# A change to a kernel

A Trainium2 kernel in raw Bass. Each change is traced through the code before it is run; then its result is given, and at the end why.

## The inputs

The reference program's inputs, by name, type and shape:

~~~text
x: float32 [32, 32, 512]
ctx_768: float32 [32, 257, 384]
mask_BxS2_bf1: bool [32, 257]
L0_xattn_Wq: float32 [512, 512]
L0_xattn_Wk: float32 [384, 512]
L0_xattn_Wv: float32 [384, 512]
L0_xattn_Wo: float32 [512, 512]
L0_attn_Wq: float32 [512, 512]
L0_attn_Wk: float32 [512, 512]
L0_attn_Wv: float32 [512, 512]
L0_attn_Wo: float32 [512, 512]
L0_attn_bo: float32 [512]
L0_ffn_n1_w: float32 [512]
L0_ffn_qkv_w: float32 [1536, 512]
L0_ffn_o_w: float32 [512, 512]
L0_ffn_n2_w: float32 [512]
L0_ffn_gate_w: float32 [8, 512]
L0_ffn_up_w: float32 [2048, 512]
L0_ffn_down_w: float32 [512, 2048]
~~~

## The kernel

This version passes the check below. Parts that the changes do not touch are left out, as marked.

~~~python
from contextlib import ExitStack
import concourse.bass as bass
from concourse import mybir
F32 = mybir.dt.float32
F32R = mybir.dt.float32r
U8 = mybir.dt.uint8
ALU = mybir.AluOpType
ACT = mybir.ActivationFunctionType
AX = mybir.AxisListType
P = 128
D = 512
KC = D // P
CC = 3
HD = 32
SEQ = 32
NB = 32
KEYS = 257
MAIN = KEYS - 1
PAIRS = NB // 2
TILES = NB * SEQ // P
HALVES = 2
HT = TILES // HALVES
HALF = HT * P
# ... lines 24 to 31 left out
CREDIT = 1
UNITS = ["x_wo", "a_v", "a_k", "a_q", "a_wo", "f_v", "f_k", "f_q", "f_wo",
         "up0", "up1", "down0", "down1", "up2", "up3", "down2", "down3"]
NU = len(UNITS)
RING = 3
# ... lines 37 to 39 left out
USE_UP = (36, 44)
USES = 52 // 2
FREES = 36 // 2
class Chain:
    def __init__(self, eng, sem):
        self.eng, self.sem, self.base, self.n = eng, sem, 0, 0
    def step(self, ins):
        ins.then_inc(self.sem, 1)
        self.n += 1
    def wait(self):
        self.eng.wait_ge(self.sem, self.base + self.n)
    def enter(self, i, per):
        self.before, self.per = self.base + self.n, per
# ... lines 53 to 56 left out
def wait(eng, sem, value):
    if not isinstance(value, int) or value > 0:
        eng.wait_ge(sem, value)
def stand_alone(eng, passed):
    eng.sem_inc(passed, 1)
def product(pe, out, left, right, first, last):
    pe.matmul(out, left[0], right[0], start=first, stop=False)
    pe.matmul(out, left[0], right[1], start=False, stop=False)
    return pe.matmul(out, left[1], right[0], start=False, stop=last)
class Shared:
    def __init__(self, nc, stack):
        self.raw = stack.enter_context(nc.sbuf_tensor("raw", [P, KC, D], F32))
        self.heads_raw = stack.enter_context(nc.sbuf_tensor("heads_raw", [P, KC, HALF], F32R))
        self.gate_raw = stack.enter_context(nc.sbuf_tensor("gate_raw", [P, KC, NE], F32))
        self.gate_s = [stack.enter_context(nc.sbuf_tensor(f"gate_{part}", [P, KC, P], F32R)) for part in ("hi", "lo")]
        self.rows = [stack.enter_context(nc.sbuf_tensor(name, [P, D], F32)) for name in ("n1_all", "n2_all", "bo_all")]
# ... lines 73 to 83 left out
def build(nc, x, ctx_main, ctx_last, mask, wq, wk, wv, units, gate, n1, n2, bo, out):
    heads_dram = nc.dram_tensor("heads_scratch", (PAIRS, P, 256), F32, kind="Internal").ap()
    vlast_dram = nc.dram_tensor("vlast_scratch", (NB, 4, P), F32, kind="Internal").ap()
    with ExitStack() as stack:
        banks = {}
        for name in ("proj0", "proj1", "tr0", "tr1", "s0", "s1", "o0", "o1"):
            banks[name] = stack.enter_context(nc.psum_tensor(name, [P, 512], F32))
# ... lines 91 to 95 left out
def cross_attention(nc, banks, ident, shared, x, ctx_main, ctx_last, mask, wq, wk, wv,
# ... lines 97 to 99 left out
    with ExitStack() as stack:
        def sb(name, shape, dt=F32):
            return stack.enter_context(nc.sbuf_tensor(name, shape, dt))
        def sem(name):
            return stack.enter_context(nc.semaphore(name))
        def split_pair(name, shape):
# ... lines 106 to 112 stand in the diff
        last_raw = sb("ctx_last_raw", [P, CC, NB])
        last_s = split_pair("ctx_last", [P, CC, P])
# ... lines 115 to 120 left out
        mask_bias = [sb(f"mask_bias{i}", [P, 2, KEYS]) for i in range(2)]
        k_t = [sb(f"k_t{i}", [P, KC, 2, 258]) for i in range(2)]
        v_sb = [sb(f"v_sb{i}", [P, 2, 2, D]) for i in range(2)]
        probs = sb("probs", [P, 2, KC, KEYS])
# ... lines 125 to 130 left out
        q_diag = sb("q_diag", [P, 4 * 4, P])
        stats = sb("stats", [P, 6])
        mean_var = sb("mean_var", [P, 2])
# ... lines 134 to 162 left out
        s_full, s_read = sem("s_full"), sem("s_read")
        bias_ready, exp_done = sem("bias_ready"), sem("exp_done")
        pt_full = [sem(f"pt_full{i}") for i in range(2)]
        pt_done = [sem(f"pt_done{i}") for i in range(2)]
# ... lines 167 to 229 left out
        def _(pool):
            chain = Chain(pool, pool_step)
# ... lines 232 to 238 stand in the diff
                                   ).then_inc(mask_ready, 1)
                wait(pool, v_full[1], 2 * q - 2 + CREDIT)
# ... lines 241 to 243 left out
                chain.step(pool.tensor_scalar(hi[:], ctx_raw[par][:], 1.0, None, ALU.mult))
                chain.wait()
                pool.tensor_tensor(lo[:], ctx_raw[par][:], hi[:].bitcast(F32), ALU.subtract
                                   ).then_inc(ctx_ready, 1)
            def root(t):
# ... lines 249 to 251 left out
                chain.wait()
# ... lines 253 to 257 left out
            chain.wait()
# ... lines 259 to 282 left out
        def _(act):
# ... lines 284 to 288 left out
            def copy_v(t, par, j):
                q = 2 * t + par
                act.wait_ge(v_full[0], 2 * q + j + 1)
                act.activation(v_sb[par][:, j, 0, :], proj[0][:], ACT.Copy).then_inc(v_done[0], 1)
            def exps(t, par, b):
                q = 2 * t + par
                act.wait_ge(bias_ready, 2 * q + b + 1)
                for g in range(KC):
                    last = act.activation(probs[:, b, g, :], probs[:, b, g, :], ACT.Exp,
                                          bias=exp_bias[:, b, g:g + 1], scale=SCALE,
                                          accum_out=denom[:, b, g:g + 1])
                last.then_inc(exp_done, 1)
# ... lines 301 to 308 left out
            def copy_q(t):
                act.wait_ge(qt_full, t + 1)
                for a in (0, 1):
                    rows = slice(32 * a, 32 * a + 32)
                    last = act.activation(q_diag[rows, :, rows],
                                          tr[0][rows, :].rearrange("p (n i) -> p n i", i=SEQ), ACT.Copy)
                last.then_inc(q_diag_ready, 1)
# ... lines 316 to 329 left out
            copy_q(0)
            copy_v(0, 0, 0)
            copy_v(0, 0, 1)
            act.wait_ge(shared.const_in, 64)
            act.wait_ge(gate_step, 2)
# ... lines 335 to 342 stand in the diff
                copy_v(t, 1, 0)
                copy_v(t, 1, 1)
# ... lines 345 to 353 stand in the diff
                copy_pt(t, 1, 1)
                copy_v(t + 1, 0, 0)
                copy_v(t + 1, 0, 1)
            even_pair(TILES - 1)
            exps(TILES - 1, 1, 0)
            exps(TILES - 1, 1, 1)
# ... lines 360 to 362 left out
        def _(dve):
            chain = Chain(dve, dve_step)
            def copy_k(t, par, j):
                q = 2 * t + par
                dve.wait_ge(k_full[1], 2 * q + j + 1)
                dve.tensor_copy(k_t[par][:, 2 * j + 1, :, 0:MAIN],
                                proj[1][:].rearrange("p (b n) -> p b n", b=2)).then_inc(k_done[1], 1)
# ... lines 370 to 373 left out
            def copy_v(t, par, j):
                q = 2 * t + par
                dve.wait_ge(v_full[1], 2 * q + j + 1 + CREDIT)
                dve.tensor_copy(v_sb[par][:, j, 1, :], proj[1][:]).then_inc(v_done[1], 1)
            def mask_max(t, par):
                q = 2 * t + par
                dve.wait_ge(mask_ready, q + 1)
                for b in range(2):
                    for g in range(KC):
# ... lines 383 to 392 stand in the diff
                q = 2 * t + par
                dve.wait_ge(pt_full[1], 2 * q + b + 1)
                dve.tensor_copy(probs_t[:, b, 1].rearrange("p g n -> p (g n)"), tr[1][:]).then_inc(pt_done[1], 1)
            def norm_stats(t):
                dve.wait_ge(x_in, 16 * t + 16)
                chain.step(dve.bn_stats(stats[:], x_raw[:]))
                chain.wait()
                stand_alone(dve, passed_dve)
                dve.bn_aggr(mean_var[:], stats[:]).then_inc(var_ready, 1)
# ... lines 402 to 405 left out
            def low_xt(t):
                dve.wait_ge(xt_hi, t + 1)
                dve.tensor_tensor(x_t[1][:].rearrange("p c n -> p (c n)"), tr[0][:],
                                  x_t[0][:].rearrange("p c n -> p (c n)").bitcast(F32), ALU.subtract
                                  ).then_inc(xt_lo, 1)
            def copy_q_rows(t):
                dve.wait_ge(q_full, t + 1)
                dve.tensor_copy(q_sb[:], tr[1][:]).then_inc(q_copied, 1)
            def copy_q(t):
                dve.wait_ge(qt_full, t + 1)
                for a in (2, 3):
                    rows = slice(32 * a, 32 * a + 32)
                    last = dve.tensor_copy(q_diag[rows, :, rows],
                                           tr[0][rows, :].rearrange("p (n i) -> p n i", i=SEQ))
                last.then_inc(q_diag_ready, 1)
            def finish_heads(t, par):
# ... lines 422 to 427 left out
                chain.wait()
# ... lines 429 to 438 left out
                chain.step(dve.tensor_tensor(heads[:], heads[:], r_denom[:].unsqueeze(2).to_broadcast([P, 8, HD]), ALU.mult))
                chain.wait()
                dve.wait_ge(heads_out[par], 16 * t + CREDIT)
# ... lines 442 to 450 stand in the diff
                dve.tensor_tensor(parts[1][:, :, 0:cols], raw[:], parts[0][:, :, 0:cols].bitcast(F32), ALU.subtract
                                  ).then_inc(w_lo, 1)
# ... lines 453 to 487 left out
            with dve.Fori(0, TILES - 1) as t:
                chain.base = chain.before + 7 * t
                even_pair(t, True)
                mask_max(t, 1)
# ... lines 492 to 500 stand in the diff
                finish_heads(t, 1)
                copy_v(t + 1, 0, 1)
# ... lines 503 to 506 left out
            copy_pt(TILES - 1, 1, 1)
# ... lines 508 to 518 stand in the diff
                        else:
                            pe.wait_ge(k_done[bank], 2 * q + 1)
                        for c in range(CC):
                            last = product(pe, proj[bank][:], [w[:, c, g * P:(g + 1) * P] for w in wk_s],
                                           [s[:, c, :] for s in ctx_s[par]], c == 0, c == CC - 1)
                        last.then_inc(k_full[bank], 1)
            def values(t, par, bs=(0, 1)):
                q = 2 * t + par
                for b in bs:
                    for bank in range(2):
                        if b == 0:
                            pe.wait_ge(k_done[bank], 2 * q + 2)
                        else:
                            pe.wait_ge(v_done[bank], 2 * q + 1)
                        at = slice(MAIN * b + P * bank, MAIN * b + P * bank + P)
                        for c in range(CC):
                            last = product(pe, proj[bank][:], [s[:, c, at] for s in ctx_s[par]],
                                           [w[:, c, :] for w in wv_s], c == 0, c == CC - 1)
                        last.then_inc(v_full[bank], 1)
            def scores(t, par):
                q = 2 * t + par
                for bank in range(2):
                    pe.wait_ge(k_done[bank], 2 * q + 2)
                pe.wait_ge(k_last_ready, q + 1)
                pe.wait_ge(q_diag_ready, 2 * t + 2)
# ... lines 544 to 560 stand in the diff
                last.then_inc(q_full, 1)
            def transpose_q(t):
                pe.wait_ge(q_copied, t + 1)
                for g in range(KC):
                    last = pe.transpose(tr[0][:, g * P:(g + 1) * P], q_sb[:, g * P:(g + 1) * P], ident[:])
# ... lines 566 to 571 stand in the diff
                        pe.wait_ge(pt_done[c], 2 * q + b + CREDIT)
                        for g in range(KC):
                            last = pe.transpose(tr[c][:, g * P:(g + 1) * P], probs[:, b, g, c * P:(c + 1) * P], ident[:])
                        last.then_inc(pt_full[c], 1)
            def attend(t, par):
                q = 2 * t + par
                for bank in range(2):
                    pe.wait_ge(v_done[bank], 2 * q + 2)
                pe.wait_ge(pv_read, q + CREDIT)
                for b in range(2):
                    for c in range(2):
                        pe.wait_ge(pt_done[c], 2 * q + b + 1 + CREDIT)
# ... lines 584 to 588 left out
            for free in (pt_done[0], pt_done[1], pv_read):
                pe.sem_inc(free, CREDIT)
# ... lines 591 to 598 left out
            for c in range(CC):
                last = product(pe, proj[1][:], [s[:, c, :] for s in last_s], [w[:, c, :] for w in wv_s],
                               c == 0, c == CC - 1)
            last.then_inc(last_v_full, 1)
# ... lines 603 to 617 stand in the diff
                values(t, 1, (1,))
# ... lines 619 to 629 stand in the diff
                attend(t, 1)
                values(t + 1, 0, (1,))
# ... lines 632 to 635 left out
def rest_of_layer(nc, banks, ident, shared, x, heads_dram, units, out):
    x_halves = x.rearrange("(h t p) d -> h p t d", h=HALVES, p=P)
    out_halves = out.rearrange("(h t p) d -> h p t d", h=HALVES, p=P)
    with ExitStack() as stack:
        def sb(name, shape, dt=F32):
            return stack.enter_context(nc.sbuf_tensor(name, shape, dt))
        def sem(name):
            return stack.enter_context(nc.semaphore(name))
        def split_pair(name, shape):
            return sb(name + "_hi", shape, F32R), sb(name + "_lo", shape, F32R)
        proj = [banks["proj0"], banks["proj1"]]
        tr = [banks["tr0"], banks["tr1"]]
        score_bank = [banks["s0"], banks["s1"]]
# ... lines 649 to 652 left out
        unit_s = [split_pair(f"unit{i}", [P, KC, D]) for i in range(RING)]
        res = sb("res", [P, HT, D])
        y = sb("y", [P, HT, D])
        heads_s = split_pair("heads_s", [P, KC, HALF])
        xt_s = sb("xt_s_hi", [P, KC, HALF], F32R), shared.heads_raw
# ... lines 658 to 669 left out
        n1_all, n2_all, bo_all = shared.rows
        minus_half = sb("c_minus_half", [P, 1])
        stats = sb("c_stats", [P, HT, 6])
        mean_var = sb("c_mean_var", [P, HT, 2])
# ... lines 674 to 689 left out
        p_full = [sem(f"p_full{i}") for i in range(2)]
        p_free = [sem(f"p_free{i}") for i in range(2)]
        t_full = [sem(f"t_full{i}") for i in range(2)]
        t_hi, x_hat_ready = sem("t_hi"), sem("c_x_hat_ready")
        t_free = [sem(f"t_free{i}") for i in range(2)]
# ... lines 695 to 700 left out
        y_ready, square_ready, rms_ready = sem("y_ready"), sem("square_ready"), sem("rms_ready")
# ... lines 702 to 709 left out
        def unit_used(u, h):
            if u < 0:
                return ((down_half, 2 * h + CREDIT), (down_full, 8 * h + CREDIT), (p_full[1], USES * h + CREDIT))[u + RING]
            last_use = {0: 3, 1: 7, 2: 14, 3: 15, 4: 19, 5: 23, 6: 30, 7: 31, 8: 35, 9: 39, 10: 43, 13: 47, 14: 51}
            if u in last_use:
                return proj_full(last_use[u], h)
            if u in (11, 15):
                return down_half, 2 * h + (1 if u == 11 else 2) + CREDIT
            return down_full, 8 * h + (4 if u == 12 else 8) + CREDIT
# ... lines 719 to 721 left out
        def _(sp):
            def load_unit(h, u):
                for v in range(2):
# ... lines 725 to 731 stand in the diff
                stand_alone(sp, passed_sp)
                sp.dma_start(out_halves[bass.ds(h, 1), :, t, :].rearrange("o p d -> (o p) d"), y[:, t, :]
                             ).then_inc(stored, 16)
            def load_x(h, t):
                sp.dma_start(res[:, t, :], x_halves[bass.ds(h, 1), :, t, :].rearrange("o p d -> (o p) d")
# ... lines 737 to 742 stand in the diff
                sp.wait_ge(p_full[1], USES * (h + 1) + CREDIT)
# ... lines 744 to 749 stand in the diff
            half(HALVES - 1)
            for t in range(HT):
                store(HALVES - 1, t)
            sp.wait_ge(stored, 16 * HT * HALVES + CREDIT)
        @block.gpsimd
        def _(pool):
            chain = Chain(pool, pool_step)
            def low_unit(h, u, vs=(0, 1)):
                hi, lo = unit_s[u % RING]
                for v in vs:
                    pool.wait_ge(unit_hi, 2 * (NU * h + u) + v + 1)
                    stand_alone(pool, passed_pool)
                    at = slice(2 * v, 2 * v + 2)
                    pool.tensor_tensor(lo[:, at, :], unit_raw[v], hi[:, at, :].bitcast(F32), ALU.subtract
                                       ).then_inc(unit_ready, 1)
            def root_var(h, stage, t):
                pool.wait_ge(var_ready, 8 * h + 4 * stage + t + 1)
                stand_alone(pool, passed_pool)
                chain.step(pool.tensor_scalar(root_in[:, 0, t:t + 1], mean_var[:, t, 1:2], LN_EPS, None, ALU.add))
                chain.wait()
                pool.tensor_tensor(rstd[:, 0, t:t + 1], root_in[:, 0, t:t + 1], minus_half[:], ALU.pow
                                   ).then_inc(rstd_ready, 1)
            def root_square(h, stage, t):
                pool.wait_ge(square_ready, 8 * h + 4 * (stage - 1) + t + 1 + CREDIT)
                stand_alone(pool, passed_pool)
                chain.step(pool.tensor_scalar(root_in[:, 1, t:t + 1], square_sum[:, t:t + 1], 1.0 / D, RMS_EPS,
                                              ALU.mult, ALU.add))
                chain.wait()
                pool.tensor_tensor(rstd[:, 1, t:t + 1], root_in[:, 1, t:t + 1], minus_half[:], ALU.pow
                                   ).then_inc(rms_ready, 1)
            chain.step(pool.memset(minus_half[:], -0.5))
# ... lines 781 to 783 left out
            chain.enter(0, per)
# ... lines 785 to 820 stand in the diff
            def high_xt(h, stage, t):
                n = 4 * stage + t
                act.wait_ge(t_full[n % 2], 6 * h + n // 2 + 1)
                act.activation(xt_s[0][:, :, t * P:(t + 1) * P],
                               tr[n % 2][:].rearrange("p (c n) -> p c n", c=KC), ACT.Copy).then_inc(t_hi, 1)
            def copy_v(h, layer, t):
                n = USE_V[layer] + t
                act.wait_ge(*proj_full(n, h))
                act.activation(v_tok[:, t, :], proj[n % 2][:], ACT.Copy).then_inc(p_free[n % 2], 1)
# ... lines 830 to 836 left out
            def copy_q(h, layer, m):
                act.wait_ge(*proj_full(USE_KQ[layer] + 2 * m + 1, h))
                act.activation(q_t[m % 2][:], proj[1][:], ACT.Copy).then_inc(p_free[1], 1)
# ... lines 840 to 852 left out
            def square(h, stage, t):
                if stage == 1:
                    act.wait_ge(y_ready, 4 * h + t + 1)
                else:
                    act.wait_ge(p_free[t % 2], FREES * h + (USE_WO[2] + t) // 2 + 1 + CREDIT)
                act.wait_ge(square_ready, 8 * h + 4 * (stage - 1) + t + CREDIT)
# ... lines 859 to 879 stand in the diff
                act.wait_ge(heads_in, 16 * h + 16)
# ... lines 881 to 883 left out
                high_unit(h, 1)
# ... lines 885 to 892 stand in the diff
                copy_v(h, 0, 2)
                copy_v(h, 0, 3)
                high_unit(h, 4)
                act.wait_ge(kdiag_ready, 2)
# ... lines 897 to 904 stand in the diff
                high_xt(h, 1, 2)
                high_unit(h, 7)
                copy_v(h, 1, 1)
                high_xt(h, 1, 3)
                copy_v(h, 1, 2)
                copy_v(h, 1, 3)
                high_unit(h, 8)
# ... lines 912 to 919 stand in the diff
                high_xt(h, 2, 3)
                act.wait_ge(gate_full, h + 1)
                act.activation(logits[:], gate_bank[0:NE, :], ACT.Copy).then_inc(logits_ready, 1)
                high_unit(h, 11)
# ... lines 924 to 945 left out
        def _(dve):
            chain = Chain(dve, dve_step)
            def low_xt(h, stage, t):
                n = 4 * stage + t
                at = slice(t * P, (t + 1) * P)
                dve.wait_ge(t_hi, 12 * h + n + 1)
                dve.tensor_tensor(xt_s[1][:, :, at], tr[n % 2][:].rearrange("p (c n) -> p c n", c=KC),
                                  xt_s[0][:, :, at].bitcast(F32), ALU.subtract).then_inc(t_free[n % 2], 1)
            def low_raw_heads(h, t):
                dve.wait_ge(heads_hi, 9 * h + 1)
                at = slice(t * P, (t + 1) * P)
                dve.tensor_tensor(heads_s[1][:, :, at].rearrange("p g (n i) -> p g n i", i=SEQ),
                                  heads_raw.rearrange("p (n g i) -> p g n i", g=4, i=SEQ)[:, :, 4 * t:4 * t + 4],
                                  heads_s[0][:, :, at].rearrange("p g (n i) -> p g n i", i=SEQ).bitcast(F32),
                                  ALU.subtract).then_inc(heads_lo, 1)
# ... lines 961 to 965 left out
            def add_res(h, stage, t):
                n = USE_WO[stage] + t
                row = y[:, t, :] if stage == 2 else res[:, t, :]
                dve.wait_ge(*proj_full(n, h))
                if stage == 0:
                    dve.wait_ge(x_in[t], 16 * h + 16)
                dve.tensor_tensor(row, proj[n % 2][:], row, ALU.add).then_inc(p_free[n % 2], 1)
                if stage < 2:
                    dve.wait_ge(p_free[n % 2], FREES * h + n // 2 + 1 + CREDIT)
                    chain.step(dve.bn_stats(stats[:, t, :], row))
                    chain.wait()
                    stand_alone(dve, passed_dve)
                    dve.bn_aggr(mean_var[:, t, :], stats[:, t, :]).then_inc(var_ready, 1)
            def layer_norm(h, stage, t):
                dve.wait_ge(rstd_ready, 8 * h + 4 * stage + t + 1)
# ... lines 981 to 987 stand in the diff
            def rms_norm(h, stage, t):
                dve.wait_ge(rms_ready, 8 * h + 4 * (stage - 1) + t + 1)
                dve.scalar_tensor_tensor(x_hat[t % 2][:], y[:, t, :], rstd[:, 1, t:t + 1],
                                         (n1_all if stage == 1 else n2_all)[:], ALU.mult, ALU.mult
                                         ).then_inc(x_hat_ready, 1)
            def softmax(h, layer, m):
                n = 4 * layer + m
                bank = score_bank[n % 2][:].rearrange("p (n j) -> p n j", j=SEQ)
                dve.wait_ge(sc_full[n % 2], 4 * h + n // 2 + 1)
                if layer == 1:
                    chain.step(dve.tensor_tensor(masked[:], bank, causal[:].unsqueeze(1).to_broadcast([P, 16, SEQ]), ALU.add))
                    chain.wait()
                    bank = masked[:]
                chain.step(dve.tensor_reduce(row_max[:], bank, AX.X, ALU.max))
                chain.wait()
                dve.tensor_tensor(pr[:], bank, row_max[:].unsqueeze(2).to_broadcast([P, 16, SEQ]), ALU.subtract
                                  ).then_inc(shifted, 1)
            def softmax_end(h, layer, m):
# ... lines 1006 to 1008 left out
                chain.wait()
                if layer == 0:
                    chain.step(dve.tensor_scalar(den[:], den[:], DEN_EPS, None, ALU.add))
                    chain.wait()
                chain.step(dve.reciprocal(r_den[:], den[:]))
                chain.wait()
                chain.step(dve.tensor_tensor(pr[:], pr[:], r_den[:].unsqueeze(2).to_broadcast([P, 16, SEQ]), ALU.mult))
                chain.wait()
# ... lines 1017 to 1023 left out
            def attention(h, layer):
                for m in range(KC):
                    softmax(h, layer, m)
# ... lines 1027 to 1032 stand in the diff
            def gate_top(h):
                dve.wait_ge(gate_t_full, h + 1)
                stand_alone(dve, passed_dve)
                for t in range(HT):
                    chain.step(dve.max(top[:, t, :], gate_t_bank[:, t * NE:(t + 1) * NE]))
                chain.wait()
                chain.step(dve.tensor_copy(g_small[:, 0, :], top[:, :, 0]))
                chain.wait()
                dve.tensor_tensor(top[:], top[:], g_small[:, 0, :].unsqueeze(2).to_broadcast([P, HT, NE]),
                                  ALU.subtract).then_inc(top_ready, 1)
            def gate_weight(h):
# ... lines 1044 to 1046 left out
                chain.wait()
                chain.step(dve.reciprocal(g_small[:, 3, :], g_small[:, 1, :]))
                chain.wait()
                chain.step(dve.tensor_tensor(g_small[:, 2, :], g_small[:, 2, :], g_small[:, 3, :], ALU.mult))
                chain.wait()
                chain.step(dve.tensor_scalar(g_small[:, 4, :], g_small[:, 2, :], TOPK_EPS, None, ALU.add))
                chain.wait()
                chain.step(dve.reciprocal(g_small[:, 3, :], g_small[:, 4, :]))
                chain.wait()
# ... lines 1056 to 1067 left out
            def add_down(h, f, t):
                dve.wait_ge(down_full, 8 * h + 4 * f + t + 1 + CREDIT)
                dve.scalar_tensor_tensor(y[:, t, :], down_bank[t][:], weight[:, t:t + 1], y[:, t, :],
                                         ALU.mult, ALU.add).then_inc(down_read, 1)
# ... lines 1072 to 1074 left out
            chain.enter(0, per)
            with dve.Fori(0, HALVES) as h:
# ... lines 1077 to 1090 stand in the diff
                attention(h, 0)
                chain.wait()
                add_res(h, 1, 0)
                add_res(h, 1, 1)
                dve.wait_ge(stored, 16 * HT * h + CREDIT)
                layer_norm(h, 1, 0)
# ... lines 1097 to 1120 stand in the diff
                    for j in range(9):
                        if j < 8:
# ... lines 1123 to 1128 left out
                    for t in range(HT):
                        add_down(h, f, t)
                        if f == 1:
                            dve.wait_ge(down_read, 8 * h + 4 * f + t + 1 + CREDIT)
                            dve.tensor_tensor(y[:, t, :], y[:, t, :], res[:, t, :], ALU.add).then_inc(final, 1)
            chain.leave(HALVES)
        @block.tensor
        def _(pe):
            def project(h, stage, t, cs=range(KC)):
                n = USE_WO[stage] + t
                u = (0, 4, 8)[stage]
                if stage == 0:
                    if t == 0:
                        pe.wait_ge(silu_ready, 16 * h + CREDIT)
                    pe.wait_ge(heads_lo, 12 * h + t + 1)
                if cs[0] == 0:
                    pe.wait_ge(*proj_free(n, h))
                for c in cs:
                    if t == 0 and c % 2 == 0:
                        pe.wait_ge(unit_ready, 2 * (NU * h + u) + c // 2 + 1)
                    if t == 0 and stage:
                        pe.wait_ge(heads_lo, 12 * h + HT + 4 * (stage - 1) + c + 1)
                    last = product(pe, proj[n % 2][:], [s[:, c, t * P:(t + 1) * P] for s in heads_s],
                                   [s[:, c, :] for s in unit_s[u % RING]], c == 0, c == KC - 1)
                if c == KC - 1:
                    last.then_inc(p_full[n % 2], 1)
            def transpose_x(h, stage, t):
                n = 4 * stage + t
                pe.wait_ge(x_hat_ready, 12 * h + n + 1)
                pe.wait_ge(t_free[n % 2], 6 * h + n // 2 + CREDIT)
                for c in range(KC):
                    last = pe.transpose(tr[n % 2][:, c * P:(c + 1) * P], x_hat[n % 2][:, c * P:(c + 1) * P], ident[:])
                last.then_inc(t_full[n % 2], 1)
            def values(h, layer, t):
                n = USE_V[layer] + t
                u = (1, 5)[layer]
                if t == 0:
                    pe.wait_ge(unit_ready, 2 * NU * h + 2 * u + 2)
                pe.wait_ge(t_free[t % 2], 6 * h + (4 * layer + t) // 2 + 1 + CREDIT)
                pe.wait_ge(*proj_free(n, h))
                for c in range(KC):
# ... lines 1170 to 1176 stand in the diff
                if k < 2:
# ... lines 1178 to 1187 stand in the diff
                features(h, (3, 7)[layer], USE_KQ[layer] + 2 * m + 1, m)
            def scores(h, layer, m):
# ... lines 1190 to 1245 left out
            def gate_transpose(h):
                pe.wait_ge(logits_ready, h + 1)
                stand_alone(pe, passed_pe)
                for t in range(HT):
                    last = pe.transpose(gate_t_bank[:, t * NE:(t + 1) * NE], logits[:, t * P:(t + 1) * P],
                                        ident[0:NE, 0:NE])
                last.then_inc(gate_t_full, 1)
            def down(h, f):
                for d in range(2):
                    u = (11, 15)[f] + d
                    pe.wait_ge(unit_ready, 2 * NU * h + 2 * u + 2)
                    pe.wait_ge(h_lo, 16 * h + 8 * f + 4 * d + 4)
                    for t in range(HT):
# ... lines 1259 to 1271 left out
                        elif t == HT - 1:
                            last.then_inc(down_half, 1)
            for free in p_full + p_free + t_free + [silu_ready, pt_low, down_read, down_half, down_full, square_ready, stored]:
                pe.sem_inc(free, CREDIT)
# ... lines 1276 to 1287 stand in the diff
                values(h, 0, 3)
                attention(h, 0)
                project(h, 1, 2)
                project(h, 1, 3)
                transpose_x(h, 1, 0)
                transpose_x(h, 1, 1)
                values(h, 1, 0)
                transpose_x(h, 1, 2)
                values(h, 1, 1)
                transpose_x(h, 1, 3)
# ... lines 1298 to 1315 stand in the diff
    import numpy as np
    import concourse.bacc as _bacc
# ... lines 1318 to 1351 left out
~~~

## The check

Each version is built for the chip and then run in the instruction-level simulator with its race detector on. The run must end, and the outputs must be finite and agree with the reference within bounds. A version can fail by a data race, a semaphore race, a deadlock, NaN or inf, wrong values, a read of memory that it has not written, or a refusal by the build. The simulator fills memory that was never written with NaN and refuses most reads of bytes that still belong to an earlier tile.

## Change 1, to the kernel above

~~~diff
--- before.py
+++ after.py
@@ -106,7 +106,7 @@
             return sb(name + "_hi", shape, F32R), sb(name + "_lo", shape, F32R)
         proj = [banks["proj0"], banks["proj1"]]
         tr = [banks["tr0"], banks["tr1"]]
-        score_bank = [banks["s0"], banks["s1"]]
+        score_bank = [banks["s0"], banks["s1"], *tr]
         out_bank = [banks["o0"], banks["o1"]]
         wv_raw, wq_raw = sb("wv_raw", [P, CC, D]), shared.raw
         wk_s, wv_s, wq_s = split_pair("wk", [P, CC, D]), split_pair("wv", [P, CC, D]), split_pair("wq", [P, KC, D])
@@ -232,7 +232,7 @@
             pool.sem_inc(v_full[1], CREDIT)
             def split_ctx(t, par):
                 q = 2 * t + par
-                wait(pool, s_read, 8 * q - 6)
+                wait(pool, s_read, 8 * q - 8 + KC)
                 pool.wait_ge(mask_in[par], 16 * t + 16)
                 stand_alone(pool, passed_pool)
                 pool.tensor_scalar(mask_bias[par][:], mask_raw[par][:], BIG, -BIG, ALU.mult, ALU.add
@@ -335,8 +335,8 @@
             act.activation(gate_s[0][:, :, 0:NE], shared.gate_raw[:], ACT.Copy).then_inc(gate_step, 1)
             def even_pair(t):
                 exps(t, 0, 0)
+                exps(t, 0, 1)
                 copy_k(t, 1, 0)
-                exps(t, 0, 1)
                 copy_k(t, 1, 1)
                 copy_pt(t, 0, 0)
                 copy_pt(t, 0, 1)
@@ -345,9 +345,9 @@
             with act.Fori(0, TILES - 1) as t:
                 even_pair(t)
                 exps(t, 1, 0)
+                exps(t, 1, 1)
                 copy_xt(t + 1)
                 copy_k(t + 1, 0, 0)
-                exps(t, 1, 1)
                 copy_k(t + 1, 0, 1)
                 copy_q(t + 1)
                 copy_pt(t, 1, 0)
@@ -383,10 +383,10 @@
                         dve.wait_ge(s_full, 8 * q + 4 * b + g + 1)
                         stand_alone(dve, passed_dve)
                         dve.tensor_tensor_reduce(
-                            out=probs[:, b, g, :], in0=score_bank[g % 2][:, 0:KEYS], in1=mask_bias[par][:, b, :],
+                            out=probs[:, b, g, :], in0=score_bank[g][:, 0:KEYS], in1=mask_bias[par][:, b, :],
                             scale=1.0, scalar=-3.0e38, op0=ALU.add, op1=ALU.max,
                             accum_out=row_max[:, b, g:g + 1]).then_inc(s_read, 1)
-                    dve.wait_ge(s_read, 8 * q + 4 * b + 6)
+                    dve.wait_ge(s_read, 8 * q + 4 * b + 4 + KC)
                     dve.tensor_scalar(exp_bias[:, b, :], row_max[:, b, :], -SCALE, None, ALU.mult
                                       ).then_inc(bias_ready, 1)
             def copy_pt(t, par, b):
@@ -442,9 +442,7 @@
                 dve.transpose(heads_t[par][:], heads[:].rearrange("p n d -> p (n d)")).then_inc(heads_ready, 1)
             for par in range(2):
                 dve.sem_inc(heads_out[par], CREDIT)
-            dve.memset(stats[:], 0.0).then_inc(s_read, 1)
-            dve.memset(mean_var[:], 0.0).then_inc(s_read, 1)
-            dve.wait_ge(s_read, 2)
+            dve.sem_inc(s_read, KC)
             for n, (raw, parts) in enumerate(((wk_raw, wk_s), (last_raw, last_s), (wv_raw, wv_s), (wq_raw, wq_s))):
                 dve.wait_ge(w_hi, n + 1)
                 cols = NB if n == 1 else D
@@ -492,9 +490,9 @@
                 low_xt(t + 1)
                 copy_k(t + 1, 0, 0)
                 copy_q_rows(t + 1)
+                copy_q(t + 1)
                 copy_k(t + 1, 0, 1)
                 last_key(t + 1, 0)
-                copy_q(t + 1)
                 copy_pt(t, 1, 0)
                 copy_pt(t, 1, 1)
                 copy_v(t + 1, 0, 0)
@@ -508,11 +506,11 @@
             finish_heads(TILES - 1, 1)
         @block.tensor
         def _(pe):
-            def keys(t, par, js):
+            def keys(t, par, j, on=(0, 1)):
                 q = 2 * t + par
                 pe.wait_ge(ctx_ready, q + 1)
-                for j in js:
-                    for bank in range(2):
+                if True:
+                    for bank in on:
                         g = 2 * j + bank
                         if j == 0:
                             wait(pe, v_done[bank], 2 * q)
@@ -544,17 +542,19 @@
                 for b in range(2):
                     for g in range(KC):
                         pe.wait_ge(s_read, 8 * q + 4 * b + g + 1)
-                        pe.matmul(score_bank[g % 2][:, 0:KEYS], q_diag[:, 4 * g + 2 * par + b, :],
+                        pe.matmul(score_bank[g][:, 0:KEYS], q_diag[:, 4 * g + 2 * par + b, :],
                                   k_t[par][:, g, b, 0:KEYS], start=True, stop=True).then_inc(s_full, 1)
             def transpose_x(t):
                 pe.wait_ge(x_hat_ready, t + 1)
-                wait(pe, pt_done[0], 4 * t - 2 + CREDIT)
+                if not isinstance(t, int):
+                    pe.wait_ge(s_read, 16 * t + KC - 1)
                 for c in range(KC):
                     last = pe.transpose(tr[0][:, c * P:(c + 1) * P], x_hat[:, c * P:(c + 1) * P], ident[:])
                 last.then_inc(xt_full, 1)
             def queries(t):
                 pe.wait_ge(xt_lo, t + 1)
-                wait(pe, pt_done[1], 4 * t - 2 + CREDIT)
+                if not isinstance(t, int):
+                    pe.wait_ge(s_read, 16 * t + KC)
                 for c in range(KC):
                     last = product(pe, tr[1][:], [s[:, c, :] for s in x_t], [w[:, c, :] for w in wq_s],
                                    c == 0, c == KC - 1)
@@ -566,6 +566,7 @@
                 last.then_inc(qt_full, 1)
             def transpose_probs(t, par):
                 q = 2 * t + par
+                pe.wait_ge(s_read, 8 * q + 8 + KC)
                 for b in range(2):
                     pe.wait_ge(exp_done, 2 * q + b + 1)
                     for c in range(2):
@@ -603,15 +604,16 @@
             transpose_x(0)
             pe.wait_ge(last_k_done, 1)
             pe.wait_ge(last_v_done, 1)
-            keys(0, 0, (0,))
+            keys(0, 0, 0)
             pe.wait_ge(w_lo, 4)
             queries(0)
-            keys(0, 0, (1,))
+            keys(0, 0, 1)
             transpose_q(0)
             values(0, 0)
             def even_pair(t):
                 scores(t, 0)
-                keys(t, 1, (0, 1))
+                keys(t, 1, 0)
+                keys(t, 1, 1)
                 transpose_probs(t, 0)
                 values(t, 1, (0,))
                 attend(t, 0)
@@ -619,11 +621,13 @@
             with pe.Fori(0, TILES - 1) as t:
                 even_pair(t)
                 scores(t, 1)
+                keys(t + 1, 0, 0, (0,))
                 transpose_x(t + 1)
-                keys(t + 1, 0, (0,))
+                keys(t + 1, 0, 0, (1,))
                 queries(t + 1)
-                keys(t + 1, 0, (1,))
+                keys(t + 1, 0, 1, (0,))
                 transpose_q(t + 1)
+                keys(t + 1, 0, 1, (1,))
                 pe.wait_ge(q_diag_ready, 2 * t + 4)
                 transpose_probs(t, 1)
                 values(t + 1, 0, (0,))
@@ -725,7 +729,7 @@
                     wait(sp, unit_ready, 2 * (NU * h + u) + v - 1)
                     sp.dma_start(unit_raw[v], units[u, :, 2 * v:2 * v + 2, :]).then_inc(unit_in[v], 16)
             def half(h):
-                for u in range(1, NU):
+                for u in range(2, NU):
                     load_unit(h, u)
             def store(h, t):
                 sp.wait_ge(final, 4 * h + t + 1)
@@ -737,6 +741,7 @@
                              ).then_inc(x_in[t], 16)
             for t in range(HT):
                 load_x(0, t)
+            load_unit(0, 1)
             with sp.Fori(0, HALVES - 1) as h:
                 half(h)
                 load_unit(h + 1, 0)
@@ -744,6 +749,7 @@
                 for par in range(2):
                     sp.wait_ge(shared.heads_out[par], 16 * TILES + CREDIT)
                 load_heads(sp, shared, heads_dram, h + 1)
+                load_unit(h + 1, 1)
                 for t in range(HT):
                     store(h, t)
                     load_x(h + 1, t)
@@ -785,36 +791,37 @@
             with pool.Fori(0, HALVES) as h:
                 chain.base = chain.before + per * h
                 low_unit(h, 0)
-                low_unit(h, 1)
+                low_unit(h, 1, (0,))
                 root_var(h, 0, 0)
+                low_unit(h, 1, (1,))
                 root_var(h, 0, 1)
-                low_unit(h, 2)
                 root_var(h, 0, 2)
+                low_unit(h, 2, (0,))
                 root_var(h, 0, 3)
-                for u in range(3, 6):
+                low_unit(h, 2, (1,))
+                for u in range(3, 7):
                     low_unit(h, u)
                 root_var(h, 1, 0)
-                low_unit(h, 6, (0,))
                 root_var(h, 1, 1)
                 root_square(h, 1, 0)
-                low_unit(h, 6, (1,))
                 root_var(h, 1, 2)
                 root_square(h, 1, 1)
+                root_square(h, 1, 2)
                 root_var(h, 1, 3)
-                root_square(h, 1, 2)
                 root_square(h, 1, 3)
-                for u in range(7, 10):
+                for u in range(7, 11):
                     low_unit(h, u)
                 for t in range(HT):
                     root_square(h, 2, t)
-                for u in range(10, NU):
+                for u in range(11, NU):
                     low_unit(h, u)
             chain.leave(HALVES)
         @block.scalar
         def _(act):
-            def high_unit(h, u):
-                act.wait_ge(*unit_used(u - RING, h))
-                for v in range(2):
+            def high_unit(h, u, vs=(0, 1)):
+                if vs[0] == 0:
+                    act.wait_ge(*unit_used(u - RING, h))
+                for v in vs:
                     act.wait_ge(unit_in[v], 16 * (NU * h + u + 1))
                     act.activation(unit_s[u % RING][0][:, 2 * v:2 * v + 2, :], unit_raw[v], ACT.Copy
                                    ).then_inc(unit_hi, 1)
@@ -859,21 +866,25 @@
                 act.activation(act_buf[0][:], y[:, t, :], ACT.Square, accum_out=square_sum[:, t:t + 1]
                                ).then_inc(square_ready, 1)
             def attention(h, layer):
+                ahead = (5, 9)[layer]
                 for m in range(KC):
                     copy_k(h, layer, m)
+                    if m == 3:
+                        high_unit(h, ahead, (0,))
                     if m >= 1:
                         exp(h, layer, m - 1)
                     copy_q(h, layer, m)
+                    if m == 3:
+                        high_unit(h, ahead, (1,))
                     if m >= 2:
                         high_heads(h, layer, m - 2)
                     if m >= 1:
                         copy_pt(h, layer, m - 1)
                 exp(h, layer, 3)
                 high_heads(h, layer, 2)
-                high_unit(h, (5, 9)[layer])
+                high_unit(h, ahead + 1)
                 copy_pt(h, layer, 3)
                 high_heads(h, layer, 3)
-                high_unit(h, (6, 10)[layer])
             act.wait_ge(ptdiag_ready, 2)
             with act.Fori(0, HALVES) as h:
                 high_unit(h, 0)
@@ -885,8 +896,8 @@
                 high_xt(h, 0, 0)
                 high_xt(h, 0, 1)
                 high_unit(h, 2)
+                copy_v(h, 0, 0)
                 high_xt(h, 0, 2)
-                copy_v(h, 0, 0)
                 high_unit(h, 3)
                 copy_v(h, 0, 1)
                 high_xt(h, 0, 3)
@@ -897,8 +908,8 @@
                 attention(h, 0)
                 square(h, 1, 0)
                 square(h, 1, 1)
+                square(h, 1, 2)
                 high_xt(h, 1, 0)
-                square(h, 1, 2)
                 high_xt(h, 1, 1)
                 copy_v(h, 1, 0)
                 square(h, 1, 3)
@@ -912,8 +923,8 @@
                 attention(h, 1)
                 square(h, 2, 0)
                 square(h, 2, 1)
+                square(h, 2, 2)
                 high_xt(h, 2, 0)
-                square(h, 2, 2)
                 high_xt(h, 2, 1)
                 square(h, 2, 3)
                 high_xt(h, 2, 2)
@@ -981,7 +992,6 @@
                 if stage == 0:
                     dve.tensor_scalar(x_hat[t % 2][:], res[:, t, :], mean_var[:, t, 0:1], rstd[:, 0, t:t + 1],
                                       ALU.subtract, ALU.mult).then_inc(x_hat_ready, 1)
-                    chain.step(dve.tensor_tensor(res[:, t, :], res[:, t, :], bo_all[:], ALU.add))
                 else:
                     dve.tensor_scalar(y[:, t, :], res[:, t, :], mean_var[:, t, 0:1], rstd[:, 0, t:t + 1],
                                       ALU.subtract, ALU.mult).then_inc(y_ready, 1)
@@ -1027,6 +1037,8 @@
                     if m == 3:
                         low_heads(h, layer, 2)
                     softmax_end(h, layer, m)
+                    if layer == 0:
+                        chain.step(dve.tensor_tensor(res[:, m, :], res[:, m, :], bo_all[:], ALU.add))
                     if m in (1, 2):
                         low_heads(h, layer, m - 1)
                 low_heads(h, layer, 3)
@@ -1077,14 +1089,17 @@
                 chain.base = chain.before + per * h
                 low_raw_heads(h, 0)
                 low_raw_heads(h, 1)
-                for t in range(HT):
-                    add_res(h, 0, t)
-                    if t < 2:
-                        low_raw_heads(h, t + 2)
-                    if t >= 1:
-                        layer_norm(h, 0, t - 1)
-                    if t >= 2:
-                        low_xt(h, 0, t - 2)
+                add_res(h, 0, 0)
+                low_raw_heads(h, 2)
+                add_res(h, 0, 1)
+                low_raw_heads(h, 3)
+                layer_norm(h, 0, 0)
+                add_res(h, 0, 2)
+                layer_norm(h, 0, 1)
+                low_xt(h, 0, 0)
+                add_res(h, 0, 3)
+                layer_norm(h, 0, 2)
+                low_xt(h, 0, 1)
                 layer_norm(h, 0, 3)
                 low_xt(h, 0, 2)
                 low_xt(h, 0, 3)
@@ -1097,24 +1112,28 @@
                 add_res(h, 1, 2)
                 layer_norm(h, 1, 1)
                 rms_norm(h, 1, 0)
-                add_res(h, 1, 3)
                 layer_norm(h, 1, 2)
                 rms_norm(h, 1, 1)
                 low_xt(h, 1, 0)
-                layer_norm(h, 1, 3)
+                add_res(h, 1, 3)
                 rms_norm(h, 1, 2)
                 low_xt(h, 1, 1)
+                layer_norm(h, 1, 3)
+                low_xt(h, 1, 2)
                 rms_norm(h, 1, 3)
-                low_xt(h, 1, 2)
                 low_xt(h, 1, 3)
                 attention(h, 1)
                 add_res(h, 2, 0)
-                for t in range(HT):
-                    if t < 3:
-                        add_res(h, 2, t + 1)
-                    rms_norm(h, 2, t)
-                    if t >= 1:
-                        low_xt(h, 2, t - 1)
+                add_res(h, 2, 1)
+                rms_norm(h, 2, 0)
+                add_res(h, 2, 2)
+                rms_norm(h, 2, 1)
+                rms_norm(h, 2, 2)
+                add_res(h, 2, 3)
+                low_xt(h, 2, 0)
+                low_xt(h, 2, 1)
+                rms_norm(h, 2, 3)
+                low_xt(h, 2, 2)
                 low_xt(h, 2, 3)
                 gate_top(h)
                 for f in range(2):
@@ -1170,7 +1189,7 @@
                     last = product(pe, proj[n % 2][:], [s[:, c, t * P:(t + 1) * P] for s in xt_s],
                                    [s[:, c, :] for s in unit_s[u % RING]], c == 0, c == KC - 1)
                 last.then_inc(p_full[n % 2], 1)
-            def features(h, u, n, m):
+            def features(h, u, n, m, half=None):
                 if m == 0:
                     pe.wait_ge(unit_ready, 2 * NU * h + 2 * u + 2)
                 k = n - USE_UP[0]
@@ -1178,10 +1197,12 @@
                     pe.wait_ge(*proj_free(n, h))
                 else:
                     pe.wait_ge(silu_ready, 16 * h + k - 1 + CREDIT)
+                at = slice(0, HALF) if half is None else slice(half * HALF // 2, (half + 1) * HALF // 2)
                 for c in range(KC):
-                    last = product(pe, proj[n % 2][:], [s[:, c, m * P:(m + 1) * P] for s in unit_s[u % RING]],
-                                   [s[:, c, :] for s in xt_s], c == 0, c == KC - 1)
-                last.then_inc(p_full[n % 2], 1)
+                    last = product(pe, proj[n % 2][:, at], [s[:, c, m * P:(m + 1) * P] for s in unit_s[u % RING]],
+                                   [s[:, c, at] for s in xt_s], c == 0, c == KC - 1)
+                if half != 0:
+                    last.then_inc(p_full[n % 2], 1)
             def keys(h, layer, m):
                 features(h, (2, 6)[layer], USE_KQ[layer] + 2 * m, m)
             def queries(h, layer, m):
@@ -1276,12 +1297,12 @@
             with pe.Fori(0, HALVES) as h:
                 project(h, 0, 0)
                 project(h, 0, 1)
+                project(h, 0, 2)
                 transpose_x(h, 0, 0)
-                project(h, 0, 2)
+                project(h, 0, 3)
                 transpose_x(h, 0, 1)
-                project(h, 0, 3)
+                values(h, 0, 0)
                 transpose_x(h, 0, 2)
-                values(h, 0, 0)
                 values(h, 0, 1)
                 transpose_x(h, 0, 3)
                 values(h, 0, 2)
@@ -1298,18 +1319,22 @@
                 values(h, 1, 2)
                 values(h, 1, 3)
                 attention(h, 1)
+                project(h, 2, 2)
+                project(h, 2, 3)
                 transpose_x(h, 2, 0)
-                project(h, 2, 2)
                 transpose_x(h, 2, 1)
-                project(h, 2, 3)
                 transpose_x(h, 2, 2)
+                pe.wait_ge(t_free[1], 6 * h + 5 + CREDIT)
+                features(h, 9, USE_UP[0], 0, half=0)
                 transpose_x(h, 2, 3)
+                features(h, 9, USE_UP[0] + 1, 1, half=0)
                 gate_logits(h)
+                features(h, 9, USE_UP[0], 0, half=1)
+                features(h, 9, USE_UP[0] + 1, 1, half=1)
+                gate_transpose(h)
                 for f in range(2):
-                    for j in range(8):
+                    for j in range(2 if f == 0 else 0, 8):
                         features(h, (9, 13)[f] + j // 4, USE_UP[f] + j, j % 4)
-                        if f == 0 and j == 0:
-                            gate_transpose(h)
                     down(h, f)
 _INPUTS = ["x", "ctx_main", "ctx_last", "mask", "wq", "wk", "wv", "units", "gate", "n1", "n2", "bo"]
 def kernel(**inputs):
~~~

### Trace

1. Hunks, in order.
- `score_bank` gains `*tr`: four score banks, s0, s1, tr0, tr1.
- `split_ctx` waits `s_read` at `8 * q - 8 + KC`.
- ACT: `exps(t, 0, 1)` and `exps(t, 1, 1)` move earlier.
- `mask_max` indexes `score_bank[g]`; its own wait becomes `+ 4 + KC`.
- DVE: two memsets and a wait go; `dve.sem_inc(s_read, KC)` replaces them. `copy_q(t + 1)` moves earlier.
- PE: `keys` takes one `j` and a bank list; `transpose_x`, `queries` and `transpose_probs` wait on `s_read`; the loop interleaves keys.
- SP: unit 1 is loaded outside `half`.
- Pool: unit order and root order change.
- ACT: `high_unit` takes `vs`; attention, `square` and `high_xt` are reordered.
- DVE: the `bo_all` add moves into `attention`; the stage 0, 1 and 2 orders are written out.
- PE: `features` gains `half`; stage 0 and 2 orders change.

2. Score credit. Score n = 8q+4b+g waits `s_read` at n+1. With 4 credits that means n-3 reads are done, so score n-4, the previous tenant of bank g, has been read. n=0..3 pass on the credit; n=4 needs 5, which is one read. The last, n=127, needs 128, so 124 reads. `mask_max` waits 8q+4b+8, which is all four reads of that b plus credit. `split_ctx` at q=2 waits 12, i.e. 8 reads, the whole of pair 0, which used the same `mask_bias`. These agree.

3. Do tr0 and tr1 collide with their older users? `scores(t, 1)` follows `attend(t, 0)` on PE, whose `pt_done[c]` waits cover both readers. `scores(t + 1, 0)` follows `attend(t, 1)`. The first trip follows `q_diag_ready` 2, so both `copy_q` reads of tr0 are over, and `q_copied` covers tr1. In the other direction `transpose_x(t + 1)` waits 16t+19; the last tr0 read (g=2, b=1, q=2t+1) is read 16t+15, plus 4 = 16t+19. `queries(t + 1)` waits 16t+20, the last tr1 read. `transpose_probs` waits 8q+12, all reads of the pair. Closed on each side.

4. Dropped memsets: `stats` and `mean_var` are written by `bn_stats` and `bn_aggr` before use, so no NaN follows from their loss.

5. Does the new cross-attention order lock up? PE: keys j0 bank 0, `transpose_x`, keys j0 bank 1, `queries`, keys j1 bank 0, `transpose_q`, keys j1 bank 1. ACT gives `copy_xt`, `copy_k` j0, `copy_k` j1, `copy_q`; DVE gives `low_xt`, `copy_k` j0, `copy_q_rows`, `copy_q`, `copy_k` j1. Keys j1 bank 0 needs ACT's j0 copy, available; `transpose_q` needs `copy_q_rows`, which needs only `queries`; keys j1 bank 1 needs DVE's j0 copy, which precedes. `exps(t, 1, 1)` needs only `mask_max`, which waits on no later key. No cycle in the printed lines.

6. SP in the second part. `load_unit(h + 1, 1)` waits for unit 0 of the next half, whose `high_unit` needs `down_half` of half h. Half h asks for nothing after that point in SP: its units are loaded by `half(h)` or earlier, and its `stored` wait is for half h-1. The x loads follow, and unit 1's wait does not pass through `x_in`. No cycle.

7. `bo_all`: four chain steps per half before, four in `attention(h, 0)` now, so the per-loop count holds. `add_res(h, 1, 0)` reads `res` after the printed `chain.wait()`.

8. `features` halves. Columns 0:256 are complete before half 1 begins, so `first_mm` clearing the bank's bits, as the Trainium skill's PSUM page describes, harms no open group. `t_free[1]` at 6h+5+CREDIT is n=9, tile 1 of stage 2; DVE does `low_xt` of tile 0 before it. `p_full` is raised once, by half 1.

9. Who frees `x_hat`? `rms_norm` writes `x_hat[t % 2]` after only `dve.wait_ge(rms_ready, ...)`; `layer_norm` at stage 0 likewise waits only `rstd_ready`. The reader is `pe.transpose(... x_hat[n % 2] ...)`. Release therefore rests on DVE order: `low_xt(t - 2)` waits `t_hi`, raised by `high_xt`, which waits `t_full`, raised by the transposes. So `low_xt` of t-2 must stand before the norm of t.
- Stage 0: ln0, ln1, `low_xt` 0, ln2, `low_xt` 1, ln3. Kept.
- Stage 1: rms0, rms1, `low_xt` 0, rms2, `low_xt` 1, rms3. Kept.
- Stage 2: add0, add1, rms0, add2, rms1, rms2, add3, `low_xt` 0, `low_xt` 1, rms3. Here rms2 writes `x_hat[0]` before `low_xt(h, 2, 0)`. The removed loop had rms1, `low_xt` 0, add3, rms2.

10. Could another path order `transpose_x(h, 2, 0)` before rms2? rms2 waits `rms_ready` 8h+7, from `root_square(h, 2, 2)` on Pool, which waits `square_ready` from `square(h, 2, 2)` on ACT. ACT now runs `square` 0, 1, 2 before `high_xt(h, 2, 0)`, so ACT has not observed `t_full` either. That `square` waits on `p_free[0]` from `add_res(h, 2, 2)`, which waits on `project(h, 2, 2)`. On PE the order is now `project(h, 2, 2)`, `project(h, 2, 3)`, `transpose_x(h, 2, 0)`: both projects precede the transposes, so neither's completion says anything about them. Pool's units up to 10 wait on uses of earlier weights. No edge runs from the four transposes of `x_hat[0]` to rms2's write.

11. Is the window real? The transposes need `x_hat_ready` from rms0 and then come behind `project(h, 2, 3)`, whose twelve matmuls need only bank 1, freed by add1. rms2 comes after an add, an ACT square, two Pool steps and rms1. In time the transposes probably finish first, so values may well be right; but nothing makes them, and a detector judges by ordering. The same happens in both halves.

12. Stage 2 deadlock: `transpose_x(h, 2, 2)` needs rms2; `low_xt` 0 needs `high_xt` 0, after `square` 2; `square` 3 follows `high_xt` 1; add3 needs `project(h, 2, 3)`, early on PE. It runs through. Stage 1: Pool does `root_square` 2 before `root_var` 3, and DVE does ln2 before add3, so rms2 gets its value.

13. Weighing: the score-bank rework and its counts close, as do the unit reorders. Lines left out, such as the gate bank's definition and the even-pair body on DVE, are not judged. What remains is the write of `x_hat[0]` by `rms_norm(h, 2, 2)` against PE's reads in `transpose_x(h, 2, 0)`, unordered on every schedule. The forecast is a data race reported on that buffer, with the run otherwise ending with plausible values.

Verdict before the run: it fails with a data race (chance of passing: 6 in 100).

### Result

The version failed with a data race.

~~~text
RaceCondition: Single-core race (core 0)
WRITE(c_x_hat0) without proper synchronization with prior op READ(c_x_hat0) which is PE instruction #2718, but this WRITE is only synchronized with PE instructions through #2705.
Prior Instruction I-4460 :  PE Matmult wait:S[t_free0]>=R[PE_tmp_4070] out=[dt.float32@tr0_set:[[512, 128], [1, 128]]] in=[dt.float32@ident_set:[[128, 128], [1, 128]], dt.float32@c_x_hat0_set:[[512, 128], [1, 128]]] start_tensor_calc=True stop_tensor_calc=True is_transpose=True tile_size=(128, 128) tile_position=(0, 0) 
Current Instruction I-3264 : DVE TensorScalarPtr wait:S[rms_ready]>=R[DVE_tmp_3078] out=[dt.float32@c_x_hat0_set:[[512, 128], [1, 512]]] in=[dt.float32@y_set+1024:[[2048, 128], [1, 512]], dt.float32@c_rstd_set+6:[[8, 128], [1, 1]], dt.float32@n2_all_set:[[512, 128], [1, 512]]] op0=AluOpType.mult reverse0=False op1=AluOpType.mult reverse1=False apply_transpose=False is_tensor_scalar_addr=False is_scalar_tensor_tensor=True is_tensor_tensor_scan=False negate_second_output=False  update:S[c_x_hat_ready]++1
~~~

## Trying a fix

Steps 9 and 10 found this: the WRITE, I-3264 on `c_x_hat0`, is `rms_norm(h, 2, 2)`; the READ, PE #2718, is a transpose of `transpose_x(h, 2, 0)`, beyond the synchronized #2705. The repair moves `low_xt(h, 2, 0)`, whose `t_hi` wait covers the transposes, ahead of that write.

~~~diff
--- before.py
+++ after.py
@@ -1129,7 +1129,7 @@
                 add_res(h, 2, 2)
                 rms_norm(h, 2, 1)
+                low_xt(h, 2, 0)
                 rms_norm(h, 2, 2)
                 add_res(h, 2, 3)
-                low_xt(h, 2, 0)
                 low_xt(h, 2, 1)
                 rms_norm(h, 2, 3)
~~~

`low_xt(h, 2, 0)` waits for `high_xt(h, 2, 0)`, which waited for the transposes, so rms2 now comes after them. No cycle is added: `square(h, 2, 2)` needs only add2, and `project(h, 2, 3)` needs bank 1 from add1, both earlier on DVE. Counts stay the same, and `low_xt` 1 still precedes rms3. The remaining risk is a fault hidden behind this one, such as in the split `features` or left-out lines. Chance of passing: 88 in 100.

The patched version passed the check.

The run confirms that `low_xt(h, 2, 0)` ahead of `rms_norm(h, 2, 2)` supplies the missing order in the simulator; the patched version was not run on a chip. The patch cures the fault. It gives up the change's run of `rms_norm(h, 2, 1)` straight into `rms_norm(h, 2, 2)`, so the second norm also waits for `high_xt(h, 2, 0)`. A DVE wait on `t_full[0]` for `6 * h + 5` before that norm would give the same order. None of the change's hunks was run alone.

## Why change 1 failed

A write to a reused buffer whose old tenant was last read by another engine needs a chain of waits from that read; a likely order in time is no such chain. The architecture page of the Trainium skill says that engines synchronise only through semaphores and that unsynchronised access is a real hazard, so a chip is exposed; no run on one is shown. Before the change, `low_xt` of tile 0 stood first, and its `t_hi` wait, through `high_xt` and `t_full`, protected the write. A second chain stood beside it: ACT ran `high_xt(h, 2, 0)` before `square(h, 2, 2)`, whose result reaches `rms_norm(h, 2, 2)` through `square_ready` and `rms_ready`. The change removed both chains, one by the DVE reorder and one by the ACT reorder, and by the PE reorder a third: `project(h, 2, 2)` stood behind `transpose_x(h, 2, 0)` on PE, and `add_res(h, 2, 2)`, ahead of the norm on DVE, waits for it.

The trace in hindsight. Steps 9 and 10 decided it, and the missing order they name is real. Step 9 is too strict where it says that release rests on DVE order and that `low_xt` of t-2 must stand before the norm of t: at stage 2 the old ACT order alone also gave the release, and step 10 is right to look for another path. Recounted: split wait 12 at q=2; 16t+19 and 16t+20 for the two transposed-bank waits; `rms_ready` 8h+7; `t_free[1]` 6h+5+CREDIT for n=9. Step 11's "transposes probably finish first" and step 13's "plausible values" are guesses; no run shows either. Step 10 took from the left-out `proj_full`, without its body, that `add_res(h, 2, 2)` waits on `project(h, 2, 2)`. The failing run confirms the missing edge in stage 2. It does not settle the deadlock steps, though the patched version, which moves only one call, ended its run.

To carry over. When a reorder on any engine takes away a wait that stood in the chain from the old tenant's last read to the write of a reused buffer, follow the semaphores that remain to the last instruction they prove complete on the reading engine.
